# A change to a kernel

A Trainium2 kernel in raw Bass. Each change is traced through the code before it is run; then its result is given, and at the end why.

## The inputs

From the reference program:

~~~python
kernel_name = 'mk_xattn_ffn_d1_seqx_r2_d8ec2c'
~~~

The reference program's inputs, by name, type and shape:

~~~text
x: float32 [8, 100, 512]
ctx_1024: float32 [8, 722, 512]
L0_xattn_in_proj_w: float32 [1536, 512]
L0_xattn_in_proj_b: float32 [1536]
L0_xattn_out_proj_w: float32 [512, 512]
L0_xattn_out_proj_b: float32 [512]
L0_xattn_wq: float32 [512, 512]
L0_xattn_bq: float32 [512]
L0_xattn_wk: float32 [512, 512]
L0_xattn_bk: float32 [512]
L0_xattn_wv: float32 [512, 512]
L0_xattn_bv: float32 [512]
L0_xattn_w1: float32 [2048, 512]
L0_xattn_b1: float32 [2048]
L0_xattn_w2: float32 [512, 2048]
L0_xattn_b2: float32 [512]
L0_xattn_g1: float32 [512]
L0_xattn_be1: float32 [512]
L0_xattn_g2: float32 [512]
L0_xattn_be2: float32 [512]
L0_xattn_g3: float32 [512]
L0_xattn_be3: float32 [512]
L0_ffn_Wg: float32 [512, 8]
L0_ffn_w1: float32 [512, 2048]
L0_ffn_w2: float32 [2048, 512]
~~~

## The kernel

This version passes the check below. Parts that the changes do not touch are left out, as marked.

~~~python
from contextlib import ExitStack
import concourse.bass as bass
from concourse import mybir
F32 = mybir.dt.float32
F32R = mybir.dt.float32r
ALU = mybir.AluOpType
ACT = mybir.ActivationFunctionType
AX = mybir.AxisListType
P = 128
B, T, D = 8, 100, 512
M = 722
FF = 2048
# ... lines 13 to 15 left out
HB = B // 2
KC = D // P
# ... lines 18 to 24 left out
EPS = 1e-5
# ... lines 26 to 99 left out
def build(nc, x, ctxt, ctxn, wvo, wts, consts, g3, be3, out):
    with ExitStack() as ctx:
        def sem(name):
            return ctx.enter_context(nc.semaphore(name))
# ... lines 104 to 160 left out
        WS = [sb("WS%d" % i, r, o + 8192, [P, KC, D]) for i, (r, o) in enumerate(wat[:3])]
        mid = sb("mid", "R5", 20480, [P, 2, HALF])
        VH, VL = [sb(name, "R4", o, [P, KC, D], F32R) for name, o in (("VH", 0), ("VL", 8192))]
        OH, OL = [sb(name, "R1", o, [P, KC, D], F32R) for name, o in (("OH", 0), ("OL", 8192))]
        VR, OR = [sb(name, "R2", o, [P, KC, D]) for name, o in (("VR", 0), ("OR", 8192))]
        off = [0]
        def small(name, shape, dt=F32):
            size = 4
            for s in shape[1:]:
                size *= s
            t = sb(name, "C", off[0], shape, dt)
            off[0] += (size + 31) // 32 * 32
            return t
        ident = small("ident", [P, P])
        cst = small("cst", [P, C_ALL])
        u_o = sb("u_o", "R2", 16384, [P, D])
        u_q = sb("u_q", "R2", 25600, [P, D])
        u_k = sb("u_k", "R2", 27648, [P, D])
        gv = small("gv", [P, 2 * KC])
        qk = small("qk", [P, KC])
        qks = small("qks", [P, 1])
        ones1 = small("ones1", [P, 1])
        wgS = small("wgS", [P, KC, 2 * NE], F32R)
        vob = small("vob", [P, KC])
        bnst = small("bnst", [T, B, 6])
        mv = small("mv", [T, B, 2])
        veps = small("veps", [T, HB])
        rstd = small("rstd", [T, B])
        nmr = small("nmr", [T, B])
        nhalf = small("nhalf", [T, HB])
        smx = small("smx", [T, B])
        snb = small("snb", [T, B])
        ssum = small("ssum", [T, B])
        srec = small("srec", [T, B])
        cshift = small("cshift", [T, B])
        gl, gtop, gexp = [sb(name, "R5", o, [T, B, NE]) for name, o in (("gl", 7296), ("gtop", 7552), ("gexp", 7808))]
        gsm = small("gsm", [T, 8, B])
        assert off[0] <= 2976, off[0]
# ... lines 199 to 205 stand in the diff
        weights_loaded = sem("weights_loaded")
        ct_loaded = [sem("ct_loaded0"), sem("ct_loaded1")]
        cn_loaded = [sem("cn_loaded0"), sem("cn_loaded1"), sem("cn_loaded2")]
        xres_loaded = sem("xres_loaded")
        gb_loaded = sem("gb_loaded")
        stored = sem("stored")
        tails_stored = sem("tails_stored")
        pool_init = sem("pool_init")
        pads_set = sem("pads_set")
        pool_step = sem("pool_step")
        rstd_ready = sem("rstd_ready")
        xres_ready = sem("xres_ready")
        w_high = sem("w_high")
        w_low = sem("w_low")
        w_low_pool = sem("w_low_pool")
        w0_low = sem("w0_low")
        wk_low_pool = sem("wk_low_pool")
        v_high, v_low = sem("v_high"), sem("v_low")
        o_high, o_low = sem("o_high"), sem("o_low")
        o_low_pool = sem("o_low_pool")
        vo_made = sem("vo_made")
        vo_high, vo_low = sem("vo_high"), sem("vo_low")
        vo_bias, vob_ready = sem("vo_bias"), sem("vob_ready")
        ct_high, ct_low = sem("ct_high"), sem("ct_low")
        cn_high, cn_low = sem("cn_high"), sem("cn_low")
        cn_low_pool = sem("cn_low_pool")
        small_high, small_low = sem("small_high"), sem("small_low")
        gemm_done = sem("gemm_done")
        act_evac, dve_evac = sem("act_evac"), sem("dve_evac")
        dve_step = sem("dve_step")
        stats_ready = sem("stats_ready")
        nmr_ready = sem("nmr_ready")
        tok_ready = sem("tok_ready")
        to_tok = sem("to_tok")
        to_feat = sem("to_feat")
        x_affine = sem("x_affine")
        x_high, x_ready = sem("x_high"), sem("x_ready")
        s_scores, s_max, s_exp, s_norm = sem("s_scores"), sem("s_max"), sem("s_exp"), sem("s_norm")
# ... lines 244 to 301 left out
            ks, es = [(0, 0), (2, 0), (2, D // 2), (0, D // 2)][i]
            return [w[SLOT[n]][:, ks:ks + 2, es:es + D // 2] for w in (WH, WL, WS)]
        def raw_block(ks, es):
            return WR[:, 2 * ks:2 * ks + 2, es * D // 2:(es + 1) * D // 2]
        def sums(t):
            lo, whole = [w[0][:, 2 * t:2 * t + 2, :] if t < 3 else w[1][:, :, :] for w in (TL, TS)]
            return TH[:, 2 * t:2 * t + 2, :], lo, whole
        def product(n, i, e):
            return gemm_count(n, 0, 2 * i + e)
        operand = {}
        for n in range(NU):
            operand[n] = (XH, XL)
        operand[U_VO] = (QH, QL)
        operand[U_CV] = (AH, AL)
        for j in range(NF):
            operand[U_F + 2 * j + 1] = operand[U_M + 2 * j + 1] = (AH, AL)
        def wait_operand(eng, n, h, k):
            if n in (U_Q, U_K):
                eng.wait_ge(x_ready, KC * h + k + 1)
            elif n == U_VO:
                eng.wait_ge(s_att_low, KC * h + k + 1)
            elif n == U_A:
                eng.wait_ge(x_ready, 8 + KC * h + k + 1)
            elif n == U_CV:
                eng.wait_ge(c_attT_low, HB * (h + 1))
            elif n >= U_F and (n - U_F) % 2:
                eng.wait_ge(dve_evac, dve_count(n - 1, h, k))
            elif n < U_M:
                eng.wait_ge(x_ready, 16 + KC * h + k + 1)
            else:
                eng.wait_ge(x_ready, 24 + KC * h + k + 1)
        block = ctx.enter_context(nc.Block())
        @block.sync
        def _(sp):
            def load_x(i):
                sp.dma_start(tok[0:TA, 2 * i:2 * i + 2, :], x[2 * i:2 * i + 2, 0:TA].rearrange("b t d -> t b d")
                             ).then_inc(x_loaded[i], 16)
            def load_x_tail(h):
# ... lines 340 to 347 stand in the diff
            load_x(0)
            load_x(1)
            load_vo(2)
            load_vo(3)
            sp.dma_start(WR[:, 0:2, :], wts[0, :, 0:2, :]).then_inc(w0_loaded, 16)
            sp.dma_start(WR[:, 2:KC, :], wts[0, :, 2:KC, :]).then_inc(weights_loaded, 16)
            load_x_tail(1)
            load_x(2)
            load_x(3)
            sp.dma_start(cst[:, :], consts).then_inc(consts_loaded, 16)
            sp.dma_start(WRK[:, :, :], wts[1]).then_inc(wk_loaded, 16)
            def load_weights(n):
                i = LOADED.index(n)
                if n == S_CQ:
                    wait_w_low(sp, U_Q, KC - 1)
                    wait_w_low(sp, U_Q, KC // 2 - 1)
                elif LOADED[i - 1] in STRASSEN:
                    at = STRASSEN.index(LOADED[i - 1])
                    sp.wait_ge(block_sum, 4 * (at + 1))
                    sp.wait_ge(block_low, 7 * at + 3)
                else:
                    wait_w_low(sp, LOADED[i - 1], KC - 1)
                if n == S_CK:
                    sp.wait_ge(u_q_ready, 1)
                elif n == U_CV:
                    sp.wait_ge(u_k_ready, 1)
                sp.dma_start(WR[:, :, :], wts[i]).then_inc(weights_loaded, 16)
            def load_ct(b):
                for i in range(2):
                    if b >= 1:
                        sp.wait_ge(ct_low, 2 * (b - 1) + i + 1)
                    sp.dma_start(ctR[:, 2 * i:2 * i + 2, :],
                                 ctxt[b, 2 * P * i:2 * P * (i + 1), :].rearrange("(k p) m -> p k m", p=P)
                                 ).then_inc(ct_loaded[i], 16)
            def load_cn(b):
                if b == 0:
                    wait_w_low(sp, U_K, KC // 2 - 1)
                    wait_w_low(sp, U_K, KC - 1)
                for i in range(3):
                    if b >= 1:
                        wait_cn_low(sp, b - 1, i)
                    if b == 0 and i == 2:
                        sp.wait_ge(pads_set, 1)
                    full = 2 if i < 2 else 1
                    sp.dma_start(cnR[:, 2 * i:2 * i + full, :],
                                 ctxn[b, 2 * P * i:2 * P * i + full * P, :].rearrange("(c p) d -> p c d", p=P)
                                 ).then_inc(cn_loaded[i], 16)
                    if i == 2:
                        rows = (MC - 1) * P
                        sp.dma_start(cnR[0:MLA, MC - 1, :], ctxn[b, rows:rows + MLA, :]).then_inc(cn_loaded[i], 16)
                        sp.dma_start(cnR[MLA:ML, MC - 1, :], ctxn[b, rows + MLA:M, :]).then_inc(cn_loaded[i], 16)
# ... lines 399 to 403 left out
            load_weights(U_CV)
            load_cn(1)
            load_ct(2)
            load_weights(U_F)
            load_ct(3)
            for b in range(B):
                if b + 2 < B:
                    load_cn(b + 2)
                if b + 4 < B:
                    load_ct(b + 4)
            load_weights(U_F + 1)
            load_weights(U_F + 2)
            sp.wait_ge(block_sum, 4)
            sp.wait_ge(c_attT, B)
            sp.dma_start(tok[0:TA, :, :], x[:, 0:TA].rearrange("b t d -> t b d")).then_inc(xres_loaded, 16)
            sp.dma_start(tok[TA:T, :, :], x[:, TA:T].rearrange("b t d -> t b d")).then_inc(xres_loaded, 16)
            sp.dma_start(g3b[:, :], g3.partition_broadcast(P)).then_inc(gb_loaded, 16)
            sp.dma_start(be3b[:, :], be3.partition_broadcast(P)).then_inc(gb_loaded, 16)
            for n in range(U_F + 3, NU):
                load_weights(n)
            def store(b, a, c):
                sp.dma_start(out[b:b + 2, 0:TA, a:c].rearrange("b t d -> t b d"),
                             outb[0:TA, b:b + 2, a:c]).then_inc(stored, 16)
            last = (KC - 1) * P
            for b in range(0, HB, 2):
                sp.wait_ge(out_ready, b + 2)
                store(b, 0, D)
            for b in range(HB, B, 2):
                sp.wait_ge(out_ready, b + 2)
                store(b, 0, last)
            for b in range(HB, B, 2):
                sp.wait_ge(out_ready, HB + b + 2)
                store(b, last, D)
            sp.wait_ge(stored, 16 * 6)
            sp.wait_ge(tails_stored, 16 * 3)
        @block.gpsimd
        def _(pool):
            pool.memset(ident[:, :], 0.0).then_inc(pool_step, 1)
            pool.wait_ge(pool_step, 1)
            pool.affine_select(out=ident[:, :], in_=ident[:, :], compare_op=ALU.not_equal, fill=1.0, base=0,
                               pattern=[[-1, P]], channel_multiplier=1).then_inc(pool_step, 1)
            pool.memset(nhalf[:, :], -0.5)
            pool.wait_ge(pool_step, 2)
            pool.memset(ones1[:, :], 1.0).then_inc(pool_init, 1)
# ... lines 448 to 458 stand in the diff
                for k in chunks:
                    pool.wait_ge(w_high, KC * WHOLE.index(n) + k + 1)
                    pool.tensor_tensor(WL[SLOT[n]][:, k, :], WR[:, k, :], raw(WH[SLOT[n]][:, k, :]),
                                       ALU.subtract).then_inc(w_low_pool, 1)
            def split_cn(b, i):
                pool.wait_ge(cn_high, 3 * b + i + 1)
                pool.tensor_tensor(cnL[:, 2 * i:2 * i + 2, :], cnR[:, 2 * i:2 * i + 2, :],
                                   raw(cnH[:, 2 * i:2 * i + 2, :]), ALU.subtract).then_inc(cn_low_pool, 1)
            def split_o(k):
                pool.wait_ge(o_high, k + 1)
                pool.tensor_tensor(OL[:, k, :], OR[:, k, :], raw(OH[:, k, :]), ALU.subtract).then_inc(o_low_pool, 1)
            def sum_blocks(n):
                pool.wait_ge(weights_loaded, 16 * LOADED.index(n))
                if BEFORE[n] is None:
                    pool.wait_ge(c_attT, B)
                    pool.wait_ge(ct_low, 2 * B)
                else:
                    pool.wait_ge(gemm_done, gemm_through(BEFORE[n]))
                if n == U_F + 4:
                    pool.wait_ge(gemm_done, gemm_through(U_F + 2))
                done = 4 * STRASSEN.index(n)
                a11, a12, a21, a22 = raw_block(0, 0), raw_block(1, 0), raw_block(0, 1), raw_block(1, 1)
                s2, s3, s1, s4 = [blocks(n, i)[2] for i in range(3, 7)]
                pool.tensor_tensor(s1, a21, a22, ALU.add).then_inc(block_sum, 1)
                pool.wait_ge(block_sum, done + 1)
                pool.tensor_tensor(s2, s1, a11, ALU.subtract).then_inc(block_sum, 1)
                pool.wait_ge(block_sum, done + 2)
                pool.tensor_tensor(s4, a12, s2, ALU.subtract).then_inc(block_sum, 1)
                pool.tensor_tensor(s3, a11, a21, ALU.subtract).then_inc(block_sum, 1)
            def sum_features(f):
                if f == 0:
                    pool.wait_ge(x_ready, 24)
                else:
                    pool.wait_ge(x_copied, 2 * KC)
                b11, b21 = XF[0][:, 0:2, :], XF[0][:, 2:4, :]
                b12, b22 = XF[1][:, 0:2, :], XF[1][:, 2:4, :]
                t2, t3, t4, t1 = [sums(t)[2] for t in range(4)]
                pool.tensor_tensor(t1, b12, b11, ALU.subtract).then_inc(feature_sum, 1)
# ... lines 497 to 535 left out
            for b in range(B):
                pool.tensor_tensor(tok[:, b, :], tok[:, b, :], be3b[0:T, :], ALU.add).then_inc(xres_ready, 1)
# ... lines 538 to 548 left out
        def _(pe):
# ... lines 550 to 641 left out
            def to_features(i, h, tiles):
                pe.wait_ge(tok_ready, 8 * i + HB * (h + 1))
                if i == 0 and h == 1:
                    pe.wait_ge(vo_low, KC)
                first = 0 if i == 0 and h == 0 else 4
                for k in range(KC):
                    for j in range(HB):
                        mm = pe.transpose(ps[:, first + k, j * T:(j + 1) * T], tiles[:, j, k * P:(k + 1) * P],
                                          ident[0:T, 0:T])
                    mm.then_inc(to_feat, 1)
            def to_tokens(i, h, n, src, chunks=range(KC)):
                for k in chunks:
                    pe.wait_ge(dve_evac, dve_count(n, h, k))
                    if (i, h, k) == (4, 1, KC - 1):
                        pe.wait_ge(out_ready, 2 * HB)
                    for j in range(HB):
                        if (i, h, k, j) == (4, 1, KC - 1, HB // 2):
                            pe.wait_ge(dve_evac, dve_count(n, h, k) + 1)
                        if k:
                            pass
                        elif i == 2 and h == 0:
                            pe.wait_ge(*((c_exp, B) if j < 2 else (c_probT_low, B)))
                        elif i == 4 and h == 1:
                            pe.wait_ge(out_ready, j + 1)
                        elif h == 1:
                            pe.wait_ge(x_ready, 8 * i + j + 1)
                            if i == 3:
                                pe.wait_ge(x_copied, j + 1)
                        else:
                            pe.wait_ge(x_ready, 8 * min(i, 4))
                        mm = pe.transpose(ps[0:T, 4 + j, k * P:(k + 1) * P], src[h][:, k, j * T:(j + 1) * T],
                                          ident[:, :])
                        if k == KC - 1 or (i, h, k) == (4, 1, KC - 2):
                            mm.then_inc(to_tok, 1)
            def self_scores(h):
                pe.wait_ge(act_evac, act_count(U_K, h, KC - 1))
                pe.wait_ge(x_ready, 2 * KC)
                for j in range(HB):
                    cols = slice(j * T, (j + 1) * T)
                    for k in range(KC):
# ... lines 682 to 691 stand in the diff
                if k % 2 == 0:
                    pe.wait_ge(o_low, k // 2 + 1)
                else:
                    pe.wait_ge(o_low_pool, k // 2 + 1)
                for e in range(KC):
                    mm = pe.matmul(ps[:, 4 + e, :], VH[:, k, e * P:(e + 1) * P], OL[:, k, :], start=False,
                                   stop=(k == KC - 1))
                    if k == KC - 1:
                        mm.then_inc(vo_made, 1)
            def combine_bias():
                pe.wait_ge(x_ready, 2 * KC)
                pe.wait_ge(u_o_ready, 1)
                for e in range(KC):
                    mm = pe.matmul(ps[:, 7, e:e + 1], u_o[:, e * P:(e + 1) * P], ones1[:, :], start=True, stop=True)
                mm.then_inc(vo_bias, 1)
            def combine_cross(k):
                wait_w_low(pe, S_CQ, k)
                wait_w_low(pe, S_CK, k)
                qh, ql = WH[SLOT[S_CQ]], WL[SLOT[S_CQ]]
                kh, kl = WH[SLOT[S_CK]], WL[SLOT[S_CK]]
                if k == 0:
                    pe.wait_ge(gv_ready, 2)
                for e in range(KC):
                    if k == 0:
                        pe.wait_ge(dve_evac, dve_count(U_VO, 1, e))
                    dst, cols = ps[:, e, :], slice(e * P, (e + 1) * P)
                    pe.matmul(dst, qh[:, k, cols], kh[:, k, :], start=(k == 0), stop=False)
                    pe.matmul(dst, qh[:, k, cols], kl[:, k, :], start=False, stop=False)
                    mm = pe.matmul(dst, ql[:, k, cols], kh[:, k, :], start=False, stop=(k == KC - 1))
                    if k == KC - 1:
                        mm.then_inc(qk_made, 1)
            def combine_cross_bias(g, u, ready):
                pe.wait_ge(ready, 1)
                pe.wait_ge(dve_evac, dve_count(U_VO, 0, g))
                pe.wait_ge(s_att_low, KC + g + 1)
                for e in range(KC):
                    mm = pe.matmul(ps[:, g, HALF + e:HALF + e + 1], u[:, e * P:(e + 1) * P], ones1[:, :],
                                   start=True, stop=True)
# ... lines 730 to 793 left out
                    wait_cn_low(pe, b, c // 2)
                    ph, pl = ptH[b % 2][:, c * T:(c + 1) * T], ptL[b % 2][:, c * T:(c + 1) * T]
                    pe.matmul(ps[0:T, 2, :], ph, cnH[:, c, :], start=(c == 0), stop=False)
                    pe.matmul(ps[0:T, 2, :], ph, cnL[:, c, :], start=False, stop=False)
                    pe.matmul(ps[0:T, 2, :], pl, cnH[:, c, :], start=False,
                              stop=(c == MC - 1)).then_inc(c_chunk, 1)
            def cross_attend_transpose(b):
                pe.wait_ge(c_att_sb, b + 1)
                if b == 0:
                    pe.wait_ge(dve_evac, dve_count(U_A, 1, 3))
                else:
                    pe.wait_ge(c_attT_low, b)
                for k in range(KC):
                    mm = pe.transpose(ps[:, 3, k * T:(k + 1) * T], utok[:, b % 2, k * P:(k + 1) * P],
                                      ident[0:T, 0:T])
                mm.then_inc(c_attT, 1)
            def gate_rows(h):
                pe.wait_ge(x_ready, 32)
                pe.wait_ge(x_copied, 2 * KC)
                for k in range(KC):
                    pe.matmul(ps[0:2 * NE, 4 + h, 0:HALF], wgS[:, k, :], half(XH, h, k), start=(k == 0), stop=False)
                    mm = pe.matmul(ps[0:2 * NE, 4 + h, 0:HALF], wgS[:, k, :], half(XL, h, k), start=False,
                                   stop=(k == KC - 1))
                mm.then_inc(g_rows, 1)
            def gate_columns():
                pe.wait_ge(g_rows_sb, 2)
                for b in range(B):
                    mm = pe.transpose(ps[0:T, 6, 2 * NE * b:2 * NE * (b + 1)], glog[:, b * T:(b + 1) * T],
                                      ident[0:2 * NE, 0:2 * NE])
                mm.then_inc(g_cols, 1)
            def units(stretch):
                for n, h in stretch:
                    if n not in STRASSEN:
                        unit(n, h)
                    elif h == 0:
                        strassen(n)
            tiles = [tok[:, 0:HB, :], tok[:, HB:B, :]]
            tiles2 = [tok2[:, 0:HB, :], tok2[:, HB:B, :]]
# ... lines 832 to 842 stand in the diff
            unit(U_K, 0, [1, 2, 3])
            unit(U_Q, 1)
            self_scores(0)
            unit(U_K, 1)
            self_prob_transpose(0)
            combine_bias()
            self_scores(1)
            self_attend(0)
            unit(U_VO, 0, [0, 1, 2])
            self_prob_transpose(1)
            unit(U_VO, 0, [3])
            self_attend(1)
            to_tokens(1, 0, U_VO, XS)
            unit(U_VO, 1, [0])
            combine_cross_bias(1, u_q, u_q_ready)
            unit(U_VO, 1, [1])
            combine_cross_bias(2, u_k, u_k_ready)
            unit(U_VO, 1, [2])
            to_features(1, 0, tiles[0])
            unit(U_VO, 1, [3])
            combine_cross(0)
            to_tokens(1, 1, U_VO, XS)
            combine_cross(1)
            combine_cross(2)
            combine_cross(3)
            to_features(1, 1, tiles[1])
            unit(U_A, 0)
            unit(U_A, 1, [0])
            cross_scores(0)
            unit(U_A, 1, [1])
            key_bias_columns()
            unit(U_A, 1, [2, 3])
            cross_prob_transpose(0)
            cross_scores(1)
            for b in range(B):
                cross_attend(b)
                if b + 1 < B:
                    cross_prob_transpose(b + 1)
# ... lines 881 to 924 left out
        def _(act):
# ... lines 926 to 1020 left out
            def normalise(i, h, dst):
                act.wait_ge(nmr_ready, 2 * i + h + 1)
                for j in range(HB // 2, HB):
                    b = HB * h + j
                    src = tok[:, b, :] if i in (0, 3) else ps[0:T, 4 + j, :]
                    act.activation(dst[:, j, :], src, ACT.Identity, bias=nmr[:, b:b + 1],
                                   scale=rstd[:, b:b + 1]).then_inc(tok_ready, 1)
# ... lines 1028 to 1049 left out
                act.wait_ge(s_max, h + 1)
                for j in range(HB):
                    b = HB * h + j
                    ex = act.activation(sprob[h][:, j, :], ps[0:T, 4 + h, j * T:(j + 1) * T], ACT.Exp,
                                        bias=snb[:, b:b + 1], scale=SCALE, accum_out=ssum[:, b:b + 1])
                ex.then_inc(s_exp, 1)
            def self_probT(h):
                act.wait_ge(s_probT, h + 1)
                act.activation(sprobT[h][:, :, :].rearrange("p a b -> p (a b)"), ps[0:T, 6 + h, 0:HALF],
                               ACT.Copy).then_inc(s_probT_sb, 1)
            def self_attended(h):
                for k in range(KC):
                    act.wait_ge(s_att, KC * h + k + 1)
                    act.activation(half(QH, h, k), ps[:, k, 0:HALF], ACT.Copy).then_inc(s_att_high, 1)
            def cross_exp(b):
                act.wait_ge(c_max, b + 1)
                if b >= 2:
                    act.wait_ge(c_probT, b - 1)
                act.activation(prob[b % 2][:, 0:M].rearrange("p (i m) -> p i m", i=2), ps[0:T, 4:6, 0:MH],
                               ACT.Exp, bias=snb[:, b:b + 1], scale=SCALE,
                               accum_out=ssum[:, b:b + 1]).then_inc(c_exp, 1)
            def cross_probT(b):
                act.wait_ge(c_probT, b + 1)
                if b >= 2:
                    act.wait_ge(c_chunk, MC * (b - 1))
                act.activation(ptH[b % 2][:, :].rearrange("p (i m) -> p i m", i=2), ps[:, 6:8, 0:3 * T],
                               ACT.Copy).then_inc(c_probT_high, 1)
            def cross_attended(b):
                act.wait_ge(c_chunk, MC * (b + 1))
                act.wait_ge(c_rec, b + 1)
                if b >= 2:
                    act.wait_ge(c_attT, b - 1)
                act.activation(utok[:, b % 2, :], ps[0:T, 2, :], ACT.Copy,
                               scale=srec[:, b:b + 1]).then_inc(c_att_sb, 1)
            def cross_attendedT(b):
                act.wait_ge(c_attT, b + 1)
                act.activation(tokens(AH, b), ps[:, 3, 0:KC * T].rearrange("p (k t) -> p k t", k=KC),
                               ACT.Copy).then_inc(c_attT_high, 1)
# ... lines 1088 to 1100 stand in the diff
            split_weights(U_Q, 2)
            split_weights(U_Q, 3)
            for e in range(KC):
                act.wait_ge(vo_made, e + 1)
                act.activation(WH[SLOT[U_VO]][:, e, :], ps[:, 4 + e, :], ACT.Copy).then_inc(vo_high, 1)
            act.wait_ge(consts_loaded, 16)
            act.activation(wgS[:, :, 0:NE], cst[:, C_WG:C_ALL].rearrange("p (k e) -> p k e", k=KC),
                           ACT.Copy).then_inc(small_high, 1)
            for k in range(KC):
                split_weights(U_K, k)
            unit(U_Q, 0, [0, 1, 2])
            normalise(0, 1, tiles[1])
            unit(U_Q, 0, [3])
            unit(U_K, 0, [0])
            norm_features(0, 1)
            unit(U_K, 0, [1, 2, 3])
            split_ct(0, 0)
            unit(U_Q, 1)
            self_exp(0)
            split_ct(0, 1)
            unit(U_K, 1)
            self_probT(0)
            self_exp(1)
            self_attended(0)
            unit(U_VO, 0, [0, 1, 2])
            self_probT(1)
            unit(U_VO, 0, [3])
            self_attended(1)
            normalise(1, 0, tiles[0])
            norm_features(1, 0)
            split_cn(0, 0)
            split_cn(0, 1)
            normalise(1, 1, tiles[1])
            split_cn(0, 2)
            act.wait_ge(qk_made, KC)
            for e in range(KC):
                act.activation(WH[SLOT[U_A]][:, e, :], ps[:, e, :], ACT.Copy).then_inc(qk_high, 1)
            norm_features(1, 1)
# ... lines 1139 to 1170 left out
            normalise(2, 0, xn[0])
# ... lines 1172 to 1178 left out
            normalise(2, 1, xn[1])
# ... lines 1180 to 1183 left out
            normalise(3, 0, tiles2[0])
# ... lines 1185 to 1190 left out
            normalise(3, 1, tiles2[1])
# ... lines 1192 to 1218 left out
        def _(dve):
            steps = [0]
            def settle(ins):
                steps[0] += 1
                ins.then_inc(dve_step, 1)
                dve.wait_ge(dve_step, steps[0])
# ... lines 1225 to 1237 left out
            def unit(n, h, groups=range(KC)):
                for e in groups:
# ... lines 1240 to 1245 left out
                    if kind == "split":
                        dve.scalar_tensor_tensor(out=half(AL, h, e), in0=src, scalar=gv[:, e:e + 1],
                                                 in1=raw(half(AH, h, e)), op0=ALU.add,
# ... lines 1249 to 1255 left out
                    elif kind == "down_residual":
                        dve.scalar_tensor_tensor(out=half(acc, h, e), in0=src,
                                                 scalar=cst[:, C_B2 + e:C_B2 + e + 1], in1=half(XF, h, e),
                                                 op0=ALU.add, op1=ALU.add).then_inc(dve_evac, 1)
                    elif kind == "residual":
                        col = C_CBV
                        bias = vob[:, e:e + 1] if n == U_VO else cst[:, col + e:col + e + 1]
                        settle(dve.scalar_tensor_tensor(out=half(XS, h, e), in0=src,
                                                        scalar=bias,
                                                        in1=raw(half(XH, h, e)), op0=ALU.add, op1=ALU.add))
                        dve.tensor_tensor(half(XS, h, e), half(XS, h, e), raw(half(XL, h, e)),
                                          ALU.add).then_inc(dve_evac, 1)
                    elif kind == "down_first":
                        dve.tensor_copy(half(acc, h, e), src).then_inc(dve_evac, 1)
                    elif kind == "down_add":
                        dve.wait_ge(dve_evac, dve_count(n - 2, h, e))
                        dve.tensor_tensor(half(acc, h, e), src, half(acc, h, e), ALU.add).then_inc(dve_evac, 1)
# ... lines 1273 to 1290 left out
            def strassen(n):
                at = STRASSEN.index(n)
                def add(i, e, dst, other, done, op=ALU.add, col=None):
# ... lines 1294 to 1297 left out
                    if col is not None and KINDS[n] == "relu_bias":
                        col += C_B1 + KC * ((n - U_F) // 2)
                        dve.scalar_tensor_tensor(out=dst, in0=src, scalar=cst[:, col:col + 1], in1=other,
                                                 op0=ALU.add, op1=op).then_inc(done, 1)
# ... lines 1302 to 1309 left out
                for e in range(2):
                    dve.wait_ge(first_copied, 2 * at + e + 1)
                    add(1, e, half(AT, 0, e), mid[:, e, :], before_relu, col=e)
# ... lines 1313 to 1316 left out
                for e in range(2):
                    add(2, e, mid[:, e, :], mid[:, e, :], two_summed)
                low(0)
                low(1)
                for e in range(2):
                    dve.wait_ge(two_summed, 2 * at + e + 1)
                    add(3, e, half(AT, 1, 2 + e), mid[:, e, :], three_summed)
                for e in range(2):
                    dve.wait_ge(three_summed, 2 * at + e + 1)
                    add(4, e, half(AT, 0, 2 + e), half(AT, 1, 2 + e), before_relu, ALU.subtract, 2 + e)
                low(2)
                low(3)
                for e in range(2):
                    add(5, e, mid[:, e, :], mid[:, e, :], four_summed)
                    add(5, e, half(AT, 1, 2 + e), half(AT, 1, 2 + e), before_relu, col=2 + e)
                low(4)
                low(5)
                for e in range(2):
                    dve.wait_ge(four_summed, 2 * at + e + 1)
                    add(6, e, half(AT, 1, e), mid[:, e, :], before_relu, col=e)
                low(6)
                low(7)
            def units(stretch):
                for n, h in stretch:
                    if n not in STRASSEN:
                        unit(n, h)
                    elif h == 0:
                        strassen(n)
            def bias_product(u, w, col, n, ready, chunks=range(KC)):
                for k in chunks:
                    if n is not None:
                        dve.wait_ge(w_high, KC * WHOLE.index(n) + k + 1)
                    b = cst[:, col + k:col + k + 1]
                    if k == 0:
                        ins = dve.tensor_scalar(u[:, :], w[:, 0, :], b, None, ALU.mult)
                    else:
                        ins = dve.scalar_tensor_tensor(out=u[:, :], in0=w[:, k, :], scalar=b, in1=u[:, :],
                                                       op0=ALU.mult, op1=ALU.add)
                    if k < KC - 1:
                        settle(ins)
                    else:
                        ins.then_inc(ready, 1)
            def statistics(h, before, js=range(HB)):
                for j in js:
                    b = HB * h + j
                    if before is None:
                        if j % 2 == 0:
                            dve.wait_ge(x_loaded[b // 2], 16)
                        if j == 0:
                            dve.wait_ge(x_tail[h], 16)
                        st = dve.bn_stats(bnst[:, b, :], tok[:, b, :])
                    else:
                        dve.wait_ge(to_tok, before + j + 1)
                        st = dve.bn_stats(bnst[:, b, :], ps[0:T, 4 + j, :])
                if js[-1] < HB - 1:
                    return
# ... lines 1373 to 1379 stand in the diff
                dve.scalar_tensor_tensor(out=nmr[:, cols], in0=mv[:, cols, 0], scalar=-1.0, in1=rstd[:, cols],
                                         op0=ALU.mult, op1=ALU.mult).then_inc(nmr_ready, 1)
                for j in range(HB // 2):
                    b = HB * h + j
                    src = tok[:, b, :] if i in (0, 3) else ps[0:T, 4 + j, :]
                    dve.tensor_scalar(dst[:, j, :], src, mv[:, b, 0:1], rstd[:, b:b + 1], ALU.subtract,
                                      ALU.mult).then_inc(tok_ready, 1)
            def affine_features(i, h, chunks=(1, 3)):
                gc, bc = (C_G1, C_E1) if i == 1 else (C_G2, C_E2)
                for k in chunks:
                    dve.wait_ge(to_feat, 8 * i + KC * h + (KC if i == 2 else k + 1))
                    dve.tensor_scalar(half(XT if i == 1 else XF, h, k), ps[:, 4 + k, 0:HALF], cst[:, gc + k:gc + k + 1],
                                      cst[:, bc + k:bc + k + 1], ALU.mult, ALU.add).then_inc(x_affine, 1)
            def norm_features(i, h, chunks=range(KC)):
                for k in chunks:
                    dve.wait_ge(x_high, 8 * i + KC * h + k + 1)
                    if i == 1:
                        key_product(h, k)
                    src = (half(XT if i == 1 else XF, h, k) if i in (1, 2) else
                           ps[:, k if (i, h) == (0, 0) else 4 + k, 0:HALF])
                    dve.tensor_tensor(half(XL, h, k), src, raw(half(XH, h, k)), ALU.subtract).then_inc(x_ready, 1)
            def key_vector(i, g):
                dve.wait_ge(gv_made, i if i else 2)
                dve.wait_ge(gemm_done, gemm_count(U_VO, 1, g))
                dve.tensor_copy(gv[:, KC * i:KC * (i + 1)], ps[:, g, HALF:HALF + KC]).then_inc(gv_ready, 1)
            def key_product(h, k):
                key = gv[:, KC + k:KC + k + 1]
                if k == 0:
                    if h == 0:
                        dve.wait_ge(gv_ready, 1)
                    dve.tensor_scalar(keyX[h][:, :], half(XT, h, 0), key, qks[:, 0:1], ALU.mult,
                                      ALU.add).then_inc(key_step, 1)
                    return
                dve.wait_ge(key_step, (KC - 1) * h + k)
                dve.scalar_tensor_tensor(out=keyX[h][:, :], in0=half(XT, h, k), scalar=key, in1=keyX[h][:, :],
                                         op0=ALU.mult, op1=ALU.add
                                         ).then_inc(key_step if k < KC - 1 else key_ready, 1)
            def self_max(h):
                dve.wait_ge(s_scores, h + 1)
                settle(dve.tensor_reduce(smx[:, HB * h:HB * (h + 1)],
# ... lines 1420 to 1422 left out
            def self_normalise(h):
                dve.wait_ge(s_exp, h + 1)
                settle(dve.reciprocal(srec[:, HB * h:HB * (h + 1)], ssum[:, HB * h:HB * (h + 1)]))
# ... lines 1426 to 1434 left out
            def cross_max(b):
                dve.wait_ge(c_scores, b + 1)
                settle(dve.tensor_reduce(smx[:, b:b + 1], ps[0:T, 4:6, 0:MH], AX.XY, ALU.max))
                settle(dve.tensor_scalar(smx[:, b:b + 1], smx[:, b:b + 1], cshift[:, b:b + 1], -SCALE, ALU.add,
                                         ALU.mult))
                dve.scalar_tensor_tensor(out=snb[:, b:b + 1], in0=cshift[:, b:b + 1], scalar=SCALE,
                                         in1=smx[:, b:b + 1], op0=ALU.mult, op1=ALU.add).then_inc(c_max, 1)
# ... lines 1442 to 1453 left out
            def last_scale(h, js):
                dve.wait_ge(stats_ready, 7 + 2 * h)
                dve.wait_ge(gb_loaded, 32)
                for j in js:
                    b = HB * h + j
                    z = dve.scalar_tensor_tensor(out=tok2[:, b, :], in0=ps[0:T, 4 + j, :], scalar=mv[:, b, 0:1],
                                                 in1=g3b[0:T, :], op0=ALU.subtract, op1=ALU.mult)
                settle(z)
            def last_residual(h, js):
                dve.wait_ge(rstd_ready, 6 + 2 * h + 1)
                dve.wait_ge(xres_ready, HB * (h + 1))
                for j in js:
                    b = HB * h + j
                    z = dve.scalar_tensor_tensor(out=tok[:, b, :], in0=tok2[:, b, :], scalar=rstd[:, b:b + 1],
                                                 in1=tok[:, b, :], op0=ALU.mult, op1=ALU.add)
                settle(z)
            def last_norm(h, first, second, third):
# ... lines 1471 to 1483 left out
                normalise(3, h, tiles2[h])
# ... lines 1485 to 1487 left out
            def gate_top():
                dve.wait_ge(g_cols, 1)
                cols = ps[0:T, 6, 0:2 * B * NE].rearrange("p (b e) -> p b e", b=B)
                settle(dve.tensor_copy(gl[:, :, :], cols[:, :, 0:NE]))
                settle(dve.tensor_tensor(gl[:, :, :], cols[:, :, NE:2 * NE], gl[:, :, :], ALU.add))
                for b in range(B):
                    tp = dve.max(gtop[:, b, :], gl[:, b, :])
                settle(tp)
# ... lines 1496 to 1498 left out
            def gate_weights():
                dve.wait_ge(g_exp, 1)
                settle(dve.tensor_reduce(gsm[:, 1, :], gexp[:, :, :], AX.X, ALU.add))
                settle(dve.reciprocal(gsm[:, 2, :], gsm[:, 1, :]))
                settle(dve.tensor_tensor(gsm[:, 3, :], gsm[:, 0, :], gsm[:, 2, :], ALU.mult))
                settle(dve.tensor_tensor(gsm[:, 4, :], gsm[:, 2, :], gsm[:, 3, :], ALU.add))
                settle(dve.tensor_scalar(gsm[:, 4, :], gsm[:, 4, :], F32_EPS, None, ALU.max))
                settle(dve.reciprocal(gsm[:, 5, :], gsm[:, 4, :]))
                settle(dve.tensor_tensor(gsm[:, 2, :], gsm[:, 2, :], gsm[:, 5, :], ALU.mult))
                settle(dve.tensor_tensor(gsm[:, 3, :], gsm[:, 3, :], gsm[:, 5, :], ALU.mult))
                dve.tensor_tensor(gsm[:, 6, :], gsm[:, 2, :], gsm[:, 3, :], ALU.add).then_inc(g_weight, 1)
            def finish(h, chunks, before):
                dve.wait_ge(g_weight, 1)
                cols = slice(chunks[0] * P, (chunks[-1] + 1) * P)
                for j in range(HB):
                    b = HB * h + j
                    dve.wait_ge(to_tok, before + j + 1)
                    dve.scalar_tensor_tensor(out=outb[:, b, cols], in0=ps[0:T, 4 + j, cols],
                                             scalar=gsm[:, 6, b:b + 1], in1=tok[:, b, cols], op0=ALU.mult,
                                             op1=ALU.add).then_inc(out_ready, 1)
            tiles = [tok[:, 0:HB, :], tok[:, HB:B, :]]
            tiles2 = [tok2[:, 0:HB, :], tok2[:, HB:B, :]]
            def split_v(k):
                dve.wait_ge(v_high, k + 1)
                dve.tensor_tensor(VL[:, k, :], VR[:, k, :], raw(VH[:, k, :]), ALU.subtract).then_inc(v_low, 1)
            def split_o(k):
                dve.wait_ge(o_high, k + 1)
                dve.tensor_tensor(OL[:, k, :], OR[:, k, :], raw(OH[:, k, :]), ALU.subtract).then_inc(o_low, 1)
# ... lines 1527 to 1532 left out
            normalise(0, 0, tiles[0])
# ... lines 1534 to 1546 left out
            normalise(0, 1, tiles[1])
# ... lines 1548 to 1554 left out
            bias_product(u_o, OR, C_BV, None, u_o_ready)
            settle(dve.tensor_tensor(qk[:, :], cst[:, C_CBQ:C_CBQ + KC], cst[:, C_CBK:C_CBK + KC], ALU.mult))
            dve.tensor_reduce(qks[:, 0:1], qk[:, :], AX.X, ALU.add).then_inc(qks_ready, 1)
# ... lines 1558 to 1562 left out
            dve.tensor_tensor(vob[:, :], ps[:, 7, 0:KC], cst[:, C_BO:C_BO + KC], ALU.add).then_inc(vob_ready, 1)
# ... lines 1564 to 1576 left out
            normalise(1, 0, tiles[0])
# ... lines 1578 to 1589 left out
            normalise(1, 1, tiles[1])
# ... lines 1591 to 1630 left out
            normalise(2, 0, xn[0])
# ... lines 1632 to 1639 left out
            normalise(2, 1, xn[1])
# ... lines 1641 to 1660 left out
            for c in range(2):
                cols = slice(c * HALF // 2, (c + 1) * HALF // 2)
                dve.wait_ge(gemm_done, gemm_count(NU - 1, 1, KC - 1) + c)
                dve.tensor_tensor(acc[1][:, KC - 1, cols], ps[:, KC - 1 if c == 0 else 0, cols],
                                  acc[1][:, KC - 1, cols], ALU.add).then_inc(dve_evac, 1)
# ... lines 1666 to 1668 left out
def kernel(**inputs):
# ... lines 1670 to 1678 left out
    wvo = np.ascontiguousarray(np.stack([block(ipw[2 * D:3 * D]), block(a["L0_xattn_out_proj_w"].T)]))
# ... lines 1680 to 1689 left out
    arrays = {
# ... lines 1691 to 1693 left out
        "wvo_in": wvo,
# ... lines 1695 to 1705 left out
~~~

## The check

Each version is built for the chip and then run in the instruction-level simulator with its race detector on. The run must end, and the outputs must be finite and agree with the reference within bounds. A version can fail by a data race, a semaphore race, a deadlock, NaN or inf, wrong values, a read of memory that it has not written, or a refusal by the build. The simulator fills memory that was never written with NaN and refuses most reads of bytes that still belong to an earlier tile. The race detector takes semaphore waits and drains, with what follows from them, as order. Queue order serves between TensorE's matmuls and transposes, except in the row-tile case below; on another engine it does not order a compute instruction's write after an earlier compute instruction's read, whatever the distance. It also counts as data races, when nothing orders them, two engines on one PSUM bank and 32-partition quadrant, reads included; two matmuls from different row tiles of one tiling mode into one bank and quadrant; and two Pool instructions in which different Q7 cores both read or both write the same 16 partitions, the cores being counted from each operand's start partition. A wait on an engine's compute instruction covers its earlier compute instructions. Most reads of SBUF or PSUM bytes last written under another tensor's name are refused, padding included.

## Change 1, to the kernel above

~~~diff
--- before.py
+++ after.py
@@ -199,7 +199,8 @@
         ps = ctx.enter_context(nc.psum_tensor("ps", [P, 8, 512], F32))
         x_loaded = [sem("x_loaded%d" % i) for i in range(4)]
         x_tail = [sem("x_tail0"), sem("x_tail1")]
-        vo_loaded = [sem("vo_loaded%d" % k) for k in range(KC)]
+        v_loaded = [sem("v_loaded%d" % k) for k in range(KC)]
+        o_loaded = [sem("o_loaded%d" % k) for k in range(KC)]
         w0_loaded = sem("w0_loaded")
         wk_loaded = sem("wk_loaded")
         consts_loaded = sem("consts_loaded")
@@ -340,8 +341,8 @@
                 bs = slice(HB * h, HB * (h + 1))
                 sp.dma_start(tok[TA:T, bs, :], x[bs, TA:T].rearrange("b t d -> t b d")).then_inc(x_tail[h], 16)
             def load_vo(k):
-                sp.dma_start(VR[:, k, :], wvo[0, :, k, :]).then_inc(vo_loaded[k], 16)
-                sp.dma_start(OR[:, k, :], wvo[1, :, k, :]).then_inc(vo_loaded[k], 16)
+                sp.dma_start(VR[:, k, :], wvo[0, :, k, :]).then_inc(v_loaded[k], 16)
+                sp.dma_start(OR[:, k, :], wvo[1, :, k, :]).then_inc(o_loaded[k], 16)
             load_vo(0)
             load_vo(1)
             load_x_tail(0)
@@ -448,11 +449,6 @@
             pool.memset(cnR[:, MC - 1, :], 0.0).then_inc(pads_set, 1)
             def inverse_deviation(i, h):
                 pool.wait_ge(stats_ready, i + 1)
-                if i >= 1:
-                    pool.wait_ge(rstd_ready, i)
-                pool.tensor_scalar(veps[:, :], mv[:, HB * h:HB * (h + 1), 1], EPS, None,
-                                   ALU.add).then_inc(pool_step, 1)
-                pool.wait_ge(pool_step, i + 3)
                 pool.tensor_tensor(rstd[:, HB * h:HB * (h + 1)], veps[:, :], nhalf[:, :],
                                    ALU.pow).then_inc(rstd_ready, 1)
             def split_weights(n, chunks=range(KC)):
@@ -682,10 +678,11 @@
                         mm = pe.matmul(ps[0:T, 4 + h, cols], qT[h][:, k, cols], kT[h][:, k, cols],
                                        start=(k == 0), stop=(k == KC - 1))
                 mm.then_inc(s_scores, 1)
-            def combine_weights(k):
+            def combine_high(k):
                 pe.wait_ge(o_high, k + 1)
                 for e in range(KC):
                     pe.matmul(ps[:, 4 + e, :], VH[:, k, e * P:(e + 1) * P], OH[:, k, :], start=(k == 0), stop=False)
+            def combine_low(k):
                 pe.wait_ge(v_low, k + 1)
                 for e in range(KC):
                     pe.matmul(ps[:, 4 + e, :], VL[:, k, e * P:(e + 1) * P], OH[:, k, :], start=False, stop=False)
@@ -832,11 +829,12 @@
             pe.wait_ge(pool_init, 1)
             for _ in range(WARM_UP):
                 pe.matmul(ps[:, 3, 0:P], ident[:, :], ident[:, :], start=True, stop=True)
-            combine_weights(0)
-            combine_weights(1)
-            combine_weights(2)
+            for k in range(KC - 1):
+                combine_high(k)
+                combine_low(k)
+            combine_high(KC - 1)
             to_features(0, 0, tiles[0])
-            combine_weights(3)
+            combine_low(KC - 1)
             unit(U_Q, 0)
             unit(U_K, 0, [0])
             to_features(0, 1, tiles[1])
@@ -1088,13 +1086,13 @@
             tiles = [tok[:, 0:HB, :], tok[:, HB:B, :]]
             tiles2 = [tok2[:, 0:HB, :], tok2[:, HB:B, :]]
             def split_vo(k):
-                act.wait_ge(vo_loaded[k], 32)
+                act.wait_ge(v_loaded[k], 16)
                 act.activation(VH[:, k, :], VR[:, k, :], ACT.Copy).then_inc(v_high, 1)
+                act.wait_ge(o_loaded[k], 16)
                 act.activation(OH[:, k, :], OR[:, k, :], ACT.Copy).then_inc(o_high, 1)
             for k in range(KC):
                 split_vo(k)
-                if k == 2:
-                    normalise(0, 0, tiles[0])
+            normalise(0, 0, tiles[0])
             split_weights(U_Q, 0)
             split_weights(U_Q, 1)
             norm_features(0, 0)
@@ -1373,7 +1371,9 @@
                 settle(st)
                 for j in range(HB):
                     ag = dve.bn_aggr(mv[:, HB * h + j, :], bnst[:, HB * h + j, :])
-                ag.then_inc(stats_ready, 1)
+                settle(ag)
+                dve.tensor_scalar(veps[:, :], mv[:, HB * h:HB * (h + 1), 1], EPS, None,
+                                  ALU.add).then_inc(stats_ready, 1)
             def normalise(i, h, dst):
                 dve.wait_ge(rstd_ready, {0: h, 1: 2 + h, 2: 4 + h, 3: 7 + 2 * h}[i] + 1)
                 cols = slice(HB * h, HB * (h + 1))
~~~

### Trace

1. The diff, in order.
   - `vo_loaded[k]` becomes `v_loaded[k]` and `o_loaded[k]`.
   - `load_vo` increments one of each per DMA.
   - `inverse_deviation` on Pool loses its `rstd_ready` wait, its `veps` instruction, and the `pool_step` increment and wait.
   - `combine_weights` is cut into `combine_high` and `combine_low` (PSUM banks 4 to 7).
   - The PE order becomes high and low for k = 0..2, `combine_high(3)`, `to_features(0, 0)` (banks 0 to 3), `combine_low(3)`.
   - ACT's `split_vo` waits 16 on each new semaphore, and `normalise(0, 0)` moves behind `split_vo(3)`.
   - `statistics` on DVE settles `ag`, writes `veps`, and increments `stats_ready` from that write.

2. Semaphore counts of the load. Each `v_loaded[k]` and `o_loaded[k]` receives exactly one DMA of 16, and ACT waits for 16. The old one took two DMAs and waited for 32. The Trainium skill's DMA page says that only the full 16 means all data has landed, and that two DMAs in flight sharing a semaphore make lower thresholds ambiguous. Here one DMA owns each semaphore, so no increment of another can meet the wait.

3. Does a reader of `OR` lose its order, since `v_high` >= k+1 no longer implies that `OR[:, k, :]` landed? `split_o` on both engines waits `o_high, k + 1`, which ACT gives after its `o_loaded[k]` wait. `bias_product(u_o, OR, C_BV, None, u_o_ready)` has no wait of its own and reads `OR[:, 3, :]`. PE's parity (`o_low` for even k, `o_low_pool` for odd) puts `split_o(3)` on Pool, so DVE need not have waited for `o_high` 4. ACT, however, passes `o_loaded[3]` before `normalise(0, 0)`, and every `x_high` increment comes after that. DVE's `norm_features` waits on `x_high`; its first calls stand in left-out lines, so that placement is not seen. Nothing printed shows a fault here.

4. PE accumulation. For k = 0, `combine_high(0)` starts banks 4..7 with `start=True`, then `combine_low(0)` adds `VL*OH` and `VH*OL`. For k = 1 and 2 the same follows with `start=False`. For k = 3, `combine_high(3)` adds, `to_features(0, 0)` transposes into banks 0..3 (`first = 0`), and `combine_low(3)` adds with `stop` and increments `vo_made` four times. The PSUM page of the Trainium skill makes the clearing of a group's first matmul a matter of its own bank, so transposes into banks 0..3 leave banks 4..7 alone. The same products are summed.

5. Can the new order hang? `to_features(0, 0)` waits `tok_ready` 4: two from DVE and two from ACT. ACT's `normalise(0, 0)` now follows `split_vo(3)`, which waits only for DMAs whose SP issues have no printed wait on compute. So `v_high` 4 and `o_high` 4 now depend on less than before. `combine_low(2)` needs `v_low` 3 and `o_low` 2. `combine_low(3)` needs `v_low` 4 and `o_low_pool` 2, and neither needs PE. No cycle shows.

6. The new DVE instruction. `mv` is read behind `settle(ag)`, whose wait covers the earlier `bn_aggr` calls. `tensor_scalar` with an fp32 immediate into SBUF is legal. `stats_ready` comes from the `veps` write, so Pool's `pool.wait_ge(stats_ready, i + 1)` orders the `veps` read after it. The count stays one per call that does not return early.

7. `veps` is one buffer of HB columns. Can DVE overwrite it while Pool still reads the last values? Trip i = 1 must write after Pool's pow of trip 0, that is after DVE has seen `rstd_ready` 1. DVE sees that in `normalise(0, 0)`. For trip 2, `normalise(0, 1)` waits 2. In the last stage `last_residual(0)` waits 7, `normalise(3, 0)` waits 8 and `last_residual(1)` waits 9. Whether each `statistics` call stands behind the matching wait is decided in left-out lines such as 1527 to 1546. That stays open and is not counted.

8. The waits that went with the removed Pool block. Pool formerly did `.then_inc(pool_step, 1)` on the `veps` instruction and then `pool.wait_ge(pool_step, i + 3)`: 3 at i = 0. That instruction followed everything in Pool's start-up, so the wait also covered the earlier `pool.memset(nhalf[:, :], -0.5)`. The pow reads `nhalf` as its second input. What orders that read now?

9. Pool's start-up by hand:
   - `memset(ident)`, giving `pool_step` 1;
   - wait for 1;
   - `affine_select`, giving `pool_step` 2;
   - `memset(nhalf)` with no increment;
   - wait for `pool_step` 2;
   - `memset(ones1)`, giving `pool_init`;
   - `memset(cnR)`, giving `pads_set`.

   The wait for 2 is met by `affine_select`, which precedes the `nhalf` memset, so it does not cover it. The start-up increments that do cover it are `pool_init` and `pads_set`. In the printed lines `pool_init` is awaited by PE before its warm-up, and `pads_set` by SP in `load_cn(0)`.

10. Does either come back to Pool before the first pow? At i = 0 Pool waits `stats_ready` 1 from DVE's `statistics(0, None)`. That call waits `x_loaded[0]`, `x_loaded[1]` and `x_tail[0]`, filled by SP DMAs issued at the very start, without `pool_init` or `pads_set`. If DVE first does `split_v` or `split_o`, those wait on ACT, which waits on DMAs only. If Pool first does `split_o(1)`, it waits `o_high`, again ACT and DMAs. PE's first product reaching DVE or ACT, through `to_feat` or `vo_made`, comes after `to_features(0, 0)` or `combine_low(3)`; the former needs this very pow through `rstd_ready` for `tok_ready`.

11. Could queue order alone suffice? Both operands start at partition 0, so the same Q7 cores write and read `nhalf`, and the GPSIMD page's warning concerns different cores. The stated check, though, takes semaphore waits and drains as order and gives queue order only between TensorE instructions. The kernel likewise waits between same-core Pool instructions: `sum_blocks` waits `block_sum, done + 1` between writing `s1` and reading it. So the `nhalf` write and the first pow's read stand unordered, unless a left-out Pool line holds a self-wait before the first call.

12. Weighing. The semaphore split, the PE regrouping and the ACT move show no fault. The overwrite of `veps` is possible but hidden. The `nhalf` read at i = 0 lost its only printed order on every schedule and is met very early. The value would probably be right, so the forecast is a data race report on `nhalf`; the remaining doubt is an unseen Pool wait or a detector lenient to a later read on one queue.

Verdict before the run: it fails with a data race (chance of passing: 33 in 100).

### Result

The version failed with a data race.

~~~text
RaceCondition: Single-core race (core 0)
READ(nhalf_151) without proper synchronization with prior op WRITE(nhalf_151) which is Pool instruction #8, but this READ is only synchronized with Pool instructions through #7.
Prior Instruction I-348 :  PL Memset out=[dt.float32@nhalf_151_set:[[4, 100], [1, 4]]] mode=Const constant=3204448256 
Current Instruction I-355 :  PL TensorTensor wait:S[stats_ready]>=1 out=[dt.float32@rstd_149_set:[[8, 100], [1, 4]]] in=[dt.float32@veps_148_set:[[4, 100], [1, 4]], dt.float32@nhalf_151_set:[[4, 100], [1, 4]]] op=AluOpType.pow  update:S[rstd_ready]++1
~~~

## Trying a fix

Steps 8 to 11 found it: I-348, Pool #8, is the `nhalf` memset; I-355 is the first pow; #7 is `affine_select`, all that `pool_step` 2 covers. The memset must precede `affine_select`. The removed `rstd_ready` wait must return on DVE, before its `veps` write (step 7).

~~~diff
--- before.py
+++ after.py
@@ -442,7 +442,7 @@
             pool.memset(ident[:, :], 0.0).then_inc(pool_step, 1)
             pool.wait_ge(pool_step, 1)
+            pool.memset(nhalf[:, :], -0.5)
             pool.affine_select(out=ident[:, :], in_=ident[:, :], compare_op=ALU.not_equal, fill=1.0, base=0,
                                pattern=[[-1, P]], channel_multiplier=1).then_inc(pool_step, 1)
-            pool.memset(nhalf[:, :], -0.5)
             pool.wait_ge(pool_step, 2)
             pool.memset(ones1[:, :], 1.0).then_inc(pool_init, 1)
@@ -1355,4 +1355,5 @@
                     else:
                         ins.then_inc(ready, 1)
+            stat_calls = [0]
             def statistics(h, before, js=range(HB)):
                 for j in js:
@@ -1373,4 +1374,7 @@
                     ag = dve.bn_aggr(mv[:, HB * h + j, :], bnst[:, HB * h + j, :])
                 settle(ag)
+                if stat_calls[0]:
+                    dve.wait_ge(rstd_ready, stat_calls[0])
+                stat_calls[0] += 1
                 dve.tensor_scalar(veps[:, :], mv[:, HB * h:HB * (h + 1), 1], EPS, None,
                                   ALU.add).then_inc(stats_ready, 1)
~~~

The memset becomes #7 and `affine_select` #8, so the unchanged wait for `pool_step` 2 covers both and no count moves. On DVE, trip i waits for `rstd_ready` i, which orders each `veps` overwrite after Pool's previous pow. The risk is a left-out Pool line that needs later DVE work before that pow and so deadlocks, or another hidden lost order. Both seem unlikely. Chance of passing: 85 in 100.

The patched version passed the check.

The run confirms the moved memset and unchanged counts: `pool_step` 2 now covers the write of `nhalf`, which cures the reported race. "must return on DVE" is unproven: step 7 left the `veps` overwrite open, and that hunk guesses at left-out lines. It may be surplus order, holding DVE until Pool's previous pow. An increment and wait on the memset itself would also serve. The patched version was not run on a chip.

## Why change 1 failed

The deciding rule comes from the stated check: only semaphore waits, drains and what follows from them order a Pool read after a Pool write. A wait on a compute instruction's increment covers that instruction and that engine's earlier compute instructions, but none issued after it.

Before the change, `pool.wait_ge(pool_step, i + 3)` protected the pow, since Pool's own `veps` instruction came after the whole start-up.

On a chip harm is unlikely: the memset and pow cover the same 100 partitions, so each Q7 core reads what it wrote, and the Trainium skill's GPSIMD page has a core finish its share before starting the next instruction, warning only of different cores. Not run.

The trace in hindsight. The forecast before the first run was right. Steps 8 to 11 decided it and hold. Step 11's proviso about an unseen Pool self-wait is settled: none covers the memset before the first pow. Steps 3 and 7 rested on left-out lines. The patched version keeps the same `bias_product` call, so the `OR` read raises no report in the simulator. Its added `rstd_ready` wait orders the `veps` overwrite, so its pass does not tell whether that overwrite was already ordered without the wait.

To carry over. When a wait is removed, here because its instruction moved to another engine, list every earlier access which that wait also covered, with an increment of its own or without, constants set at start-up included, and find what now orders each later access that conflicts with it.
